# A change to a kernel

A Trainium2 kernel in raw Bass. Each change is traced through the code before it is run; then its result is given, and at the end why.

## The inputs

From the reference program:

~~~python
kernel_name = 'mk_xattn_ffn_d4_seqx_r4_b75f92'
~~~

The reference program's inputs, by name, type and shape:

~~~text
x: float32 [4, 512, 256]
ctx_1024: float32 [4, 1601, 256]
L0_xattn_wq_w: float32 [256, 256]
L0_xattn_wk_w: float32 [256, 256]
L0_xattn_wv_w: float32 [256, 256]
L0_xattn_dense_w: float32 [256, 256]
L0_xattn_wq_b: float32 [256]
L0_xattn_wk_b: float32 [256]
L0_xattn_wv_b: float32 [256]
L0_xattn_dense_b: float32 [256]
L0_ffn_Wg: float32 [256, 8]
L0_ffn_We: float32 [8, 256, 256]
L0_ffn_be: float32 [8, 256]
L1_xattn_Wq: float32 [256, 256]
L1_xattn_bq: float32 [256]
L1_xattn_Wk: float32 [256, 256]
L1_xattn_bk: float32 [256]
L1_xattn_Wv: float32 [256, 256]
L1_xattn_bv: float32 [256]
L1_xattn_Wo: float32 [256, 256]
L1_xattn_bo: float32 [256]
L1_ffn_W_router: float32 [256, 4]
L1_ffn_W1: float32 [4, 256, 1024]
L1_ffn_b1: float32 [4, 1024]
L1_ffn_Wo: float32 [1024, 256]
L1_ffn_bo: float32 [256]
L1_ffn_ln_gamma: float32 [256]
L1_ffn_ln_beta: float32 [256]
L2_xattn_Wq: float32 [256, 256]
L2_xattn_Wk: float32 [256, 256]
L2_xattn_Wv: float32 [256, 256]
L2_xattn_Wo: float32 [256, 256]
L2_ffn_w_shared_in: float32 [256, 512]
L2_ffn_w_shared_out: float32 [256, 256]
L2_ffn_w1_shared: float32 [256, 512]
L2_ffn_w2: float32 [8, 256, 256]
L2_ffn_w_gate: float32 [256, 8]
L2_ffn_gate_bias: float32 [8]
L3_xattn_Wq: float32 [256, 256]
L3_xattn_bq: float32 [256]
L3_xattn_Wk: float32 [256, 256]
L3_xattn_bk: float32 [256]
L3_xattn_Wv: float32 [256, 256]
L3_xattn_bv: float32 [256]
L3_xattn_Wo: float32 [256, 256]
L3_xattn_bo: float32 [256]
L3_ffn_W1: float32 [256, 128]
L3_ffn_b1: float32 [128]
L3_ffn_W2: float32 [128, 16]
L3_ffn_b2: float32 [16]
L3_ffn_Wg1: float32 [256, 128]
L3_ffn_bg1: float32 [128]
L3_ffn_Wg2: float32 [128, 1]
L3_ffn_bg2: float32 [1]
L3_ffn_expert_scales: float32 [16, 256]
L3_ffn_expert_biases: float32 [16, 256]
~~~

## The kernel

This version passes the check below. Parts that the changes do not touch are left out, as marked.

~~~python
from contextlib import ExitStack
import numpy as np
import concourse.bass as bass
from concourse import mybir
F32 = mybir.dt.float32
BF16 = mybir.dt.bfloat16
U32 = mybir.dt.uint32
ALU = mybir.AluOpType
ACT = mybir.ActivationFunctionType
AX = mybir.AxisListType
P = 128
BATCH, SEQ, DM = 4, 512, 256
CTX = 1601
HEADS, DH = 16, 16
TOK = BATCH * SEQ
TILES = TOK // P
KC = DM // P
BANK = 512
LN_EPS = 1e-5
GROUP = 4
GROUPS = HEADS // GROUP
KEY_CHUNKS = [(k, min(P, CTX - k)) for k in range(0, CTX, P)]
KEY_BLOCKS = [(k, min(BANK, CTX - k)) for k in range(0, CTX, BANK)]
MAX_SPLIT = 4
MAX_BLOCKS = [(CTX * i // MAX_SPLIT, CTX * (i + 1) // MAX_SPLIT - CTX * i // MAX_SPLIT) for i in range(MAX_SPLIT)]
K_PART = [0, 1, 2, 0, 1, 2, 0]
Q_PART = [0, 0, 0, 1, 1, 1, 2]
# ... lines 28 to 33 stand in the diff
        self.sem, self.n = sem, 0
def flat(needs):
    for t in needs:
        if isinstance(t, list):
            yield from flat(t)
        elif t is not None:
            yield t
class Queue:
    def __init__(self, engine, done):
        self.engine, self.done, self.items, self.passed = engine, done, [], {}
    def __call__(self, emit, *needs, done=None, by=1, signal=True):
        most = {}
        for count, value in flat(needs):
            most[count] = max(value, most.get(count, 0))
        waits = [(c, v) for c, v in most.items() if self.passed.get(c, 0) < v]
        self.passed.update(waits)
        count = (done or self.done) if signal else None
        if count:
            count.n += by
        self.items.append((waits, emit, count, by))
        return (count, count.n) if count else None
    def run(self, eng):
        for waits, emit, count, by in self.items:
# ... lines 57 to 59 left out
            if count:
                ins.then_inc(count.sem, by)
class Slot:
    def __init__(self, ap, count=None):
        self.ap, self.free, self.count = ap, [], count
class Ring:
    def __init__(self, slots):
        self.slots, self.at = slots, -1
# ... lines 68 to 74 stand in the diff
            sem_n[0] += 1
            return Count(top.enter_context(nc.semaphore(f"{name}_{sem_n[0]}")))
        pe = Queue("tensor", new_count("pe_done"))
        dve = Queue("vector", new_count("dve_done"))
        act = Queue("scalar", new_count("act_done"))
        pool = Queue("gpsimd", new_count("pool_done"))
# ... lines 81 to 83 left out
        def dma_count(name):
            c = new_count(name)
            dma_counts.append(c)
            return c
        def load(count, dst, src, *needs):
            return sp(lambda e: e.dma_start(dst, src), *needs, done=count, by=16)
        def fence():
            return [(q.done, q.done.n) for q in compute if q.done.n] + [(c, c.n) for c in dma_counts if c.n]
        def sbuf(scope, name, shape, dt=F32):
            sem_n[0] += 1
            return scope.enter_context(nc.sbuf_tensor(f"{name}_{sem_n[0]}", shape, dt))
# ... lines 95 to 98 left out
        ident = sbuf(top, "ident", [P, P])
# ... lines 100 to 106 left out
        psum = top.enter_context(nc.psum_tensor("psum", [P, 8, BANK], F32))
        banks = [Slot(psum[:, i, :]) for i in range(8)]
        def mm(dst, pairs, *needs, tile_position=None):
            for i, (lhsT, rhs) in enumerate(pairs):
                first, last = i == 0, i == len(pairs) - 1
                def emit(e, lhsT=lhsT, rhs=rhs, first=first, last=last):
                    if tile_position is None:
                        return e.matmul(dst, lhsT, rhs, start=first, stop=last)
# ... lines 115 to 122 stand in the diff
        identb_ready = pool(lambda e: e.tensor_copy(identb[:, :], ident[:, :]), ident_ready)
# ... lines 124 to 130 stand in the diff
            for t in range(TILES):
                a = dve(lambda e, t=t: e.bn_aggr(meanvar[:, t, :], stats[:, t, :]), s)
            v = dve(lambda e: e.tensor_scalar(veps[:, :], meanvar[:, :, 1], eps, None, ALU.add), a)
            sq = act(lambda e: e.activation(rstd[:, :], veps[:, :], ACT.Sqrt), v)
            r = dve(lambda e: e.reciprocal(rstd[:, :], rstd[:, :]), sq)
            n = dve(lambda e: e.tensor_tensor(ntmp[:, :], rstd[:, :], rstd[:, :], ALU.mult), r)
            n = dve(lambda e: e.tensor_tensor(ntmp[:, :], ntmp[:, :], veps[:, :], ALU.mult), n)
            n = dve(lambda e: e.tensor_scalar(ntmp[:, :], ntmp[:, :], -0.5, 1.5, ALU.mult, ALU.add), n)
            return dve(lambda e: e.tensor_tensor(rstd[:, :], rstd[:, :], ntmp[:, :], ALU.mult), n)
        def normed(dst, src, t, *needs):
            return dve(lambda e: e.tensor_scalar(dst, src, meanvar[:, t, 0:1], rstd[:, t:t + 1],
                                                 ALU.subtract, ALU.mult), *needs)
        def layer_norm(h, start):
            ready = layer_norm_stats(x, [state["x"], start], LN_EPS)
            ring = Ring(banks)
            hs = []
            whole = []
            for g in range(TILES // 4):
                tiles = []
# ... lines 150 to 152 left out
                for c in range(KC):
                    bank = ring.next()
                    for i in range(4):
                        tr = pe(lambda e, i=i, c=c, g=g, bank=bank: e.transpose(
# ... lines 157 to 162 left out
        def load_weight(scope, count, name, src, start):
            n_in, n_out = src.shape
            w = sbuf(scope, name, [P, n_in // P, n_out])
            return w, load(count, w[:, :, :], src.rearrange("(k p) n -> p k n", p=P), start)
        def load_columns(scope, count, name, src, start):
            n = src.shape[0]
            w = sbuf(scope, name, [P, n // P])
            return w, sp(lambda e: e.dma_start(w[:, :], src.rearrange("(k p) -> p k", p=P),
                                               allow_slow_non_contiguous=True), start, done=count, by=16)
        def load_rows(scope, count, name, src, start):
            n = src.shape[0]
            w = sbuf(scope, name, [P, n])
            return w, load(count, w[:, :], src.rearrange("(a n) -> a n", a=1).partition_broadcast(P), start)
        k_parts_dram = scratch("k_parts_dram", [2, HEADS, 3 * DH, CTX], BF16)
        q_parts_dram = scratch("q_parts_dram", [2, HEADS, PAIR_ROWS, SEQ], BF16)
# ... lines 178 to 206 stand in the diff
                ctxn = Slot(sbuf(sc, "ctxn", [P, GROUPS, SEQ]))
                mpart = Slot(sbuf(sc, "mpart", [P, 4 * GROUP, MAX_SPLIT]))
                mrow = sbuf(sc, "mrow", [P, 4 * GROUP])
# ... lines 210 to 243 stand in the diff
                for s in kst:
                    ones = pool(lambda e, s=s: e.memset(s.ap[96:P, :, :], 1.0), start, ones)
                    s.free = [ones]
# ... lines 247 to 325 stand in the diff
                        def step(i=i):
                            bank = misc.next()
                            chunks = KEY_CHUNKS[i:i + 2]
                            for j, (k0, kn) in enumerate(chunks):
                                t = mm(bank.ap[0:kn, j * DM:(j + 1) * DM],
                                       [(ctxT.ap[:, k, k0:k0 + kn], wv[:, k, :]) for k in range(KC)],
                                       S["ctx"], w_ready, bank.free)
                            n = len(chunks)
                            dst = slot.ap[0:kn, i:i + n, :, 0:DH]
                            src = bank.ap[0:kn, 0:n * DM].rearrange("p (c h d) -> p c h d", c=n, d=DH)
                            if biased:
                                rows = bv[0:kn, :].rearrange("p (h d) -> p h d", d=DH).unsqueeze(1)
                                rows = rows.to_broadcast([kn, n, HEADS, DH])
                                e = dve(lambda e: e.tensor_tensor(dst, src, rows, ALU.add), t, slot.free, w_ready)
                            else:
                                e = dve(lambda e: e.tensor_copy(dst, src), t, slot.free)
                            ctxT.free.append(t)
                            bank.free = [e]
                            S["v", b] = [e, slot.free]
                        steps.append(step)
                    return steps
                def load_unit(u):
# ... lines 348 to 358 stand in the diff
                        S["unit", u] = [t, q, list(ks.free)]
                        if g == GROUPS - 1:
                            S["kst_read", b] = [t, q]
                    return [step]
                def maxima(u):
                    ks, qs = kst[u % 3], qst[u % 3]
# ... lines 365 to 382 stand in the diff
                        a = dve(lambda e: e.tensor_scalar(mpb[:, 0, :], mrow[:, :], -1.0, None, ALU.mult), t,
                                S.get("mpb_free"))
                        a = dve(lambda e: e.scalar_tensor_tensor(out=mrest[:, :], in0=mrow[:, :], scalar=-1.0,
                                                                 in1=mpb[:, 0, :], op0=ALU.mult, op1=ALU.subtract), a)
                        a = dve(lambda e: e.tensor_copy(mpb[:, 1, :], mrest[:, :]), a)
                        a = dve(lambda e: e.tensor_tensor(mpb[:, 2, :], mrest[:, :], mpb[:, 1, :], ALU.subtract), a)
                        S["mparts", u] = a
                    def turn():
                        bank = misc.next()
                        rows = MAX_ROWS * 4 * GROUP
# ... lines 393 to 398 left out
                        for i in range(MAX_ROWS):
                            d = load(mT.count, qs.ap[PAIR_ROWS + i:PAIR_ROWS + i + 1, :, :]
                                     .rearrange("p h (a q) -> p (h a) q", q=P),
                                     mT.ap[i * 4 * GROUP:(i + 1) * 4 * GROUP, :], c, qs.free, S["unit", u])
                        mT.free = [d]
                        S["maxrows", u] = d
                    return steps + [close, turn]
                def finish(u):
# ... lines 407 to 413 stand in the diff
                        acc.free = [t]
                        S["accs", u] = t
                    def denominators():
                        bank = misc.next()
                        for qt in range(SEQ // P):
                            t = mm(bank.ap[:, qt * GROUP:(qt + 1) * GROUP],
# ... lines 420 to 426 stand in the diff
                        bank = misc.next()
                        for qt in range(SEQ // P):
                            spread = rden.ap[:, qt * GROUP:(qt + 1) * GROUP, :].rearrange("p j r -> p (j r)")
                            t = mm(bank.ap[:, qt * P:(qt + 1) * P], [(spread, ident[:, :])],
                                   S["rden", u], bank.free)
                        r = dve(lambda e: e.tensor_tensor(ctxn.ap[:, g, :], accs.ap[:, :], bank.ap, ALU.mult),
                                t, ctxn.free)
                        rden.free, accs.free, bank.free = [t], [r], [r]
                        S["ctxn", b] = r
                    return [evacuate], ([denominators, divide] if softmax else [])
                def project(b):
                    steps = []
                    for t0 in range(0, SEQ // P, 2):
                        def step(t0=t0):
                            bank = misc.next()
                            for j in range(2):
                                q0 = (t0 + j) * P
                                t = mm(bank.ap[:, j * DM:(j + 1) * DM],
# ... lines 445 to 451 stand in the diff
                        steps.append(step)
                    return steps
                def attend(u):
                    b, g = divmod(u, GROUPS)
                    ks, qs = kst[u % 3], qst[u % 3]
# ... lines 457 to 536 stand in the diff
        def banks_free():
            for b in banks:
                b.free = fence()
        def iota_rows(sc, n, start):
            t32 = sbuf(sc, "iota_i", [P, n], mybir.dt.int32)
            t = sbuf(sc, "iota", [P, n])
            a = pool(lambda e: e.iota(t32[:, :], pattern=[[1, n]], base=0, channel_multiplier=0), start)
            return t, pool(lambda e: e.tensor_copy(t[:, :], t32[:, :]), a)
        def tokens_logits(dst, w, w_ready, hT_ready, n, bank, K=KC, lhs=None):
# ... lines 546 to 554 left out
        def softmax_rows(sc, v, n, ready, divide=True):
# ... lines 556 to 593 left out
        def ffn0():
            E = 8
            start = fence()
            banks_free()
            with ExitStack() as sc:
                W = dma_count("ffn0_w")
# ... lines 600 to 605 left out
                wg, w_ready = load_weight(sc, W, "wg", I["L0_ffn_Wg"], start)
                iota, iota_ready = iota_rows(sc, E, start)
                _, hT_ready = layer_norm(h, start)
# ... lines 609 to 624 left out
                ring = Ring(banks)
# ... lines 626 to 646 left out
        def autocorrelation():
# ... lines 648 to 651 left out
            with ExitStack() as sc:
                W = dma_count("l1x_w")
                h = sbuf(sc, "h", [P, TILES, DM])
                wq, _ = load_weight(sc, W, "wq", I["L1_xattn_Wq"], start)
                wk, _ = load_weight(sc, W, "wk", I["L1_xattn_Wk"], start)
                wv, _ = load_weight(sc, W, "wv", I["L1_xattn_Wv"], start)
                wo, _ = load_weight(sc, W, "wo", I["L1_xattn_Wo"], start)
                bq, _ = load_rows(sc, W, "bq", I["L1_xattn_bq"], start)
                bk, _ = load_rows(sc, W, "bk", I["L1_xattn_bk"], start)
                bv, _ = load_rows(sc, W, "bv", I["L1_xattn_bv"], start)
# ... lines 662 to 832 left out
        def ffn1():
            E, INNER = 4, 1024
# ... lines 835 to 837 left out
            with ExitStack() as sc:
                W = dma_count("ffn1_w")
# ... lines 840 to 917 left out
        def ffn2():
            E = 8
            start = fence()
            banks_free()
            with ExitStack() as sc:
                W = dma_count("ffn2_w")
# ... lines 924 to 931 left out
                wg, w_ready = load_weight(sc, W, "wg", I["L2_ffn_w_gate"], start)
                iota, iota_ready = iota_rows(sc, E, start)
                _, hT_ready = layer_norm(h, start)
                probs = sbuf(sc, "probs", [P, TILES, E])
# ... lines 936 to 945 left out
                ring = Ring(banks)
# ... lines 947 to 987 left out
        def ffn3():
            E, RH = 16, 128
            start = fence()
            banks_free()
            with ExitStack() as sc:
                W = dma_count("ffn3_w")
# ... lines 994 to 1004 left out
                w_ready = load(W, sb_[:, 1, :], I["L3_ffn_expert_biases"], start)
                iota, iota_ready = iota_rows(sc, E, start)
                _, hT_ready = layer_norm(h, start)
                relu = sbuf(sc, "relu", [P, TOK])
                tanh = sbuf(sc, "tanh", [P, TOK])
                ring = Ring(banks)
# ... lines 1011 to 1037 left out
                ring = Ring(banks)
                store = dma_count("store")
                for t in range(TILES):
# ... lines 1041 to 1043 left out
                    a = dve(lambda e, t=t, bank=bank: e.tensor_tensor(h[:, t, :], h[:, t, :], bank.ap[:, 0:DM],
                                                                      ALU.mult), m)
                    a2 = dve(lambda e, t=t, bank=bank: e.tensor_tensor(x[:, t, :], x[:, t, :], bank.ap[:, DM:2 * DM],
                                                                       ALU.add), m)
                    a = dve(lambda e, t=t: e.tensor_tensor(x[:, t, :], x[:, t, :], h[:, t, :], ALU.add), a, a2)
                    bank.free = [a2]
                state["x"] = [a]
# ... lines 1051 to 1056 stand in the diff
                      state["x"])
        sp(lambda e: e.nop(), stored, signal=False)
        block = top.enter_context(nc.Block())
        @block.tensor
        def _(e):
            pe.run(e)
# ... lines 1063 to 1098 left out
def kernel(**inputs):
# ... lines 1100 to 1109 left out
    named, I = {}, {}
    for name, a in arrays.items():
        named[f"in_{name}"] = a
        I[name] = nc.dram_tensor(f"in_{name}", a.shape, _mybir.dt.from_np(a.dtype), kind="ExternalInput").ap()
# ... lines 1114 to 1117 left out
~~~

## The check

Each version is built for the chip and then run in the instruction-level simulator with its race detector on. The run must end, and the outputs must be finite and agree with the reference within bounds. A version can fail by a data race, a semaphore race, a deadlock, NaN or inf, wrong values, a read of memory that it has not written, or a refusal by the build. The simulator fills memory that was never written with NaN and refuses most reads of bytes that still belong to an earlier tile.

## Change 1, to the kernel above

~~~diff
--- before.py
+++ after.py
@@ -28,6 +28,8 @@
 PAIR_ROWS = DH * len(K_PART)
 MAX_ROWS = 3
 STACK = PAIR_ROWS + MAX_ROWS
+LEAD = 0.25
+BEHIND = 2
 VW = DH + 1
 class Count:
     def __init__(self, sem):
@@ -68,7 +70,12 @@
     def next(self):
         self.at += 1
         return self.slots[self.at % len(self.slots)]
-def build(nc, I, out, stop=99):
+def spread_over(steps, begin, end):
+    return [(begin + (i + 0.5) * (end - begin) / len(steps), step) for i, step in enumerate(steps)]
+def in_time(timed):
+    for _, _, step in sorted((time, n, step) for n, (time, step) in enumerate(timed)):
+        step()
+def build(nc, I, out):
     with ExitStack() as top:
         sem_n = [0]
         def new_count(name):
@@ -115,8 +122,10 @@
                     return e.matmul(dst, lhsT, rhs, start=first, stop=last, tile_position=tile_position)
                 token = pe(emit, *(needs if first else ()), signal=last)
             return token
-        x_in = dma_count("x_in")
-        x_ready = load(x_in, x[:, :, :], I["x"].rearrange("b s d -> (b s) d").rearrange("(t p) d -> p t d", p=P))
+        x_in = [dma_count(f"x_in{b}") for b in range(BATCH)]
+        def load_x():
+            state["x"] = [load(x_in[b], x[:, 4 * b:4 * b + 4, :], I["x"][b].rearrange("(t p) d -> p t d", p=P))
+                          for b in range(BATCH)]
         zero = pool(lambda e: e.memset(ident[:, :], 0.0))
         ident_ready = pool(lambda e: e.affine_select(out=ident[:, :], in_=ident[:, :], compare_op=ALU.not_equal,
                                                      fill=1.0, base=0, pattern=[[-1, P]], channel_multiplier=1), zero)
@@ -124,7 +133,7 @@
         zero = pool(lambda e: e.memset(sel_den[:, :], 0.0))
         sel_ready = pool(lambda e: e.affine_select(out=sel_den[:, :], in_=sel_den[:, :], compare_op=ALU.not_equal,
                                                    fill=1.0, base=-DH, pattern=[[-32, GROUP]], channel_multiplier=1), zero)
-        state = {"x": [x_ready]}
+        state = {}
         def layer_norm_stats(src, needs, eps):
             for t in range(TILES):
                 s = dve(lambda e, t=t: e.bn_stats(stats[:, t, :], src[:, t, :]), needs)
@@ -178,29 +187,42 @@
         def attention(tag, softmax, biased):
             start = fence()
             with ExitStack() as sc:
-                W = dma_count(f"{tag}_weights")
-                wk, _ = load_weight(sc, W, "wk", I[f"{tag}_wk"], start)
+                WK, W = dma_count(f"{tag}_key_weights"), dma_count(f"{tag}_weights")
+                ctxT = Slot(sbuf(sc, "ctxT", [P, KC, CTX]), dma_count(f"{tag}_ctx"))
+                wk, wk_ready = load_weight(sc, WK, "wk", I[f"{tag}_wk"], start)
+                if biased:
+                    bk, wk_ready = load_columns(sc, WK, "bk", I[f"{tag}_bk"], start)
+                S = {}
+                def load_ctx(b):
+                    def step():
+                        S["ctx"] = load(ctxT.count, ctxT.ap[:, :, :],
+                                        I["ctxT"][:, b, :].rearrange("(k p) s -> p k s", p=P), ctxT.free, start)
+                        ctxT.free = []
+                    return [step]
+                load_ctx(0)[0]()
+                if "x" not in state:
+                    load_x()
                 wq, _ = load_weight(sc, W, "wq", I[f"{tag}_wq"], start)
                 wv, _ = load_weight(sc, W, "wv", I[f"{tag}_wv"], start)
                 wo = sbuf(sc, "wo", [P, GROUPS, DM])
                 wo_zero = pool(lambda e: e.memset(wo[:, :, :], 0.0), start)
+                if biased:
+                    bq, _ = load_columns(sc, W, "bq", I[f"{tag}_bq"], start)
+                    bv, _ = load_rows(sc, W, "bv", I[f"{tag}_bv"], start)
+                    bo, _ = load_rows(sc, W, "bo", I[f"{tag}_bo"], start)
                 wo_src = I[f"{tag}_wo"].rearrange("(g j d) n -> j d g n", g=GROUPS, j=GROUP)
                 for j in range(GROUP):
                     w_ready = load(W, wo[32 * j:32 * j + DH, :, :], wo_src[j], wo_zero)
-                if biased:
-                    bk, _ = load_columns(sc, W, "bk", I[f"{tag}_bk"], start)
-                    bq, _ = load_columns(sc, W, "bq", I[f"{tag}_bq"], start)
-                    bv, _ = load_rows(sc, W, "bv", I[f"{tag}_bv"], start)
-                    bo, w_ready = load_rows(sc, W, "bo", I[f"{tag}_bo"], start)
-                ctxT = Slot(sbuf(sc, "ctxT", [P, KC, CTX]), dma_count(f"{tag}_ctx"))
                 kp = Slot(sbuf(sc, "kp", [P, KC, 3, CTX], BF16))
                 kp_stores = [dma_count(f"{tag}_kp{c}") for c in range(KC)]
-                qp = Slot(sbuf(sc, "qp", [P, KC, 3, SEQ], BF16), dma_count(f"{tag}_qp"))
+                qp = Slot(sbuf(sc, "qp", [P, KC, 3, SEQ], BF16))
+                qp_stores = [dma_count(f"{tag}_qp{c}") for c in range(KC)]
                 rest = Ring([Slot(sbuf(sc, "rest", [P, BANK])) for _ in range(2)])
                 vt = Ring([Slot(sbuf(sc, "vt", [P, len(KEY_CHUNKS), HEADS, VW])) for _ in range(2)])
                 kst = [Slot(sbuf(sc, "kst", [P, GROUP, CTX], BF16), dma_count(f"{tag}_kst{i}")) for i in range(3)]
                 qst = [Slot(sbuf(sc, "qst", [P, GROUP, SEQ], BF16), dma_count(f"{tag}_qst{i}")) for i in range(3)]
-                probs = Ring([Slot(sbuf(sc, "probs", [P, 2 * BANK])) for _ in range(5)])
+                probs_all = sbuf(sc, "probs", [P, 10, BANK])
+                probs = Ring([Slot(probs_all[:, i, :]) for i in range(10)])
                 accs = Slot(sbuf(sc, "accs", [P, BANK]))
                 rsmall = sbuf(sc, "rsmall", [P, 4 * GROUP])
                 rden = Slot(sbuf(sc, "rden", [P, 4 * GROUP, 32]))
@@ -210,34 +232,39 @@
                 mrest = sbuf(sc, "mrest", [P, 4 * GROUP])
                 mpb = sbuf(sc, "mpb", [P, MAX_ROWS, 4 * GROUP], BF16)
                 mT = Slot(sbuf(sc, "mT", [MAX_ROWS * 4 * GROUP, P], BF16), dma_count(f"{tag}_mT"))
-                s_slots = Ring([Slot(psum[:, 0:2, :].rearrange("p a n -> p (a n)")),
-                                Slot(psum[:, 2:4, :].rearrange("p a n -> p (a n)"))])
-                acc = Slot(psum[:, 4, :])
-                m_banks = Ring([Slot(psum[:, 5, :]), Slot(psum[:, 6, :])])
-                misc = Ring([Slot(psum[:, 7, :])] + ([] if softmax else [Slot(psum[:, 5, :]), Slot(psum[:, 6, :])]))
-                with ExitStack() as hsc:
-                    h = ctxn_view = None
-                    hrow = [Slot(probs.slots[i].ap[:, :].rearrange("p (t d) -> p t d", d=DM)) for i in range(4)]
-                    ready = layer_norm_stats(x, [state["x"], start], LN_EPS)
-                    ring = Ring(banks)
-                    hT_ready = []
-                    for g in range(TILES // 4):
-                        tiles = [normed(hrow[g].ap[:, i, :], x[:, 4 * g + i, :], 4 * g + i, ready, start)
-                                 for i in range(4)]
+                s_slots = Ring([Slot(psum[:, i, :]) for i in ((0, 1, 2) if softmax else (0, 1, 2, 4, 5))])
+                acc = Slot(psum[:, 3, :])
+                m_banks = Ring([Slot(psum[:, i, :]) for i in (4, 5, 6)])
+                misc = Ring([Slot(psum[:, 7, :])] + ([] if softmax else [Slot(psum[:, 6, :])]))
+                ready = layer_norm_stats(x, [state["x"], start], LN_EPS)
+                turn_banks = Ring(banks[0:3])
+                hT_ready = {}
+                normed_all = []
+                def normed_rows(g):
+                    return probs_all[:, 2 * g:2 * g + 2, :].rearrange("p n (t d) -> p (n t) d", d=DM)
+                for g in range(BATCH):
+                    rows = normed_rows(g)
+                    normed_all.append([normed(rows[:, i, :], x[:, 4 * g + i, :], 4 * g + i, ready, start)
+                                       for i in range(4)])
+                def turn_rows_of(g):
+                    def step():
+                        rows = normed_rows(g)
                         for c in range(KC):
-                            bank = ring.next()
+                            bank = turn_banks.next()
                             for i in range(4):
-                                tr = pe(lambda e, i=i, c=c, g=g, bank=bank: e.transpose(
-                                    bank.ap[:, i * P:(i + 1) * P], hrow[g].ap[:, i, c * P:(c + 1) * P], ident[:, :]),
-                                    tiles[i], ident_ready, start, bank.free)
+                                tr = pe(lambda e, i=i, c=c, bank=bank: e.transpose(
+                                    bank.ap[:, i * P:(i + 1) * P], rows[:, i, c * P:(c + 1) * P], ident[:, :]),
+                                    normed_all[g], ident_ready, start, bank.free)
                             dst = hT[:, c, g * BANK:(g + 1) * BANK]
                             bank.free = [act(lambda e, dst=dst, bank=bank: e.activation(dst, bank.ap, ACT.Copy), tr)]
-                        probs.slots[g].free = [tr]
-                        hT_ready.append(list(bank.free))
-                    ln_read = tiles[-1]
-                in_psum = hT_ready[-1]
-                for s in s_slots.slots + [acc] + m_banks.slots + misc.slots:
-                    s.free = list(in_psum)
+                        probs.slots[2 * g].free = probs.slots[2 * g + 1].free = [tr]
+                        hT_ready[g] = list(bank.free)
+                        for s in s_slots.slots[0:3]:
+                            s.free = list(bank.free)
+                    return [step]
+                ln_read = normed_all[-1][-1]
+                for s in [acc] + m_banks.slots + misc.slots + s_slots.slots:
+                    s.free = [start]
                 for b in banks:
                     b.free = []
                 ones = wo_zero
@@ -247,79 +274,74 @@
                 for s in vt.slots:
                     ones = pool(lambda e, s=s: e.memset(s.ap[:, :, :, DH:VW], 1.0), start, ones)
                     s.free = [ones]
-                if biased:
-                    bo_rows = bo[:, :].unsqueeze(1).to_broadcast([P, TILES, DM])
-                    x_biased = pool(lambda e: e.tensor_tensor(x[:, :, :], x[:, :, :], bo_rows, ALU.add),
-                                    ln_read, w_ready, ones)
-                    bq_scaled = dve(lambda e: e.tensor_scalar(bq[:, :], bq[:, :], DH ** -0.5, None, ALU.mult), w_ready)
-                else:
-                    x_biased, bq_scaled = ln_read, None
+                def add_output_bias():
+                    if biased:
+                        bo_rows = bo[:, :].unsqueeze(1).to_broadcast([P, TILES, DM])
+                        S["x_biased"] = pool(lambda e: e.tensor_tensor(x[:, :, :], x[:, :, :], bo_rows, ALU.add),
+                                             ln_read, w_ready, ones)
+                    else:
+                        S["x_biased"] = ln_read
                 acc.free = [dve(lambda e: e.memset(acc.ap, 0.0), acc.free)]
                 x_tokens = []
-                S = {}
-                def load_ctx(b):
-                    def step():
-                        S["ctx"] = load(ctxT.count, ctxT.ap[:, :, :],
-                                        I["ctxT"][:, b, :].rearrange("(k p) s -> p k s", p=P), ctxT.free, start)
-                        ctxT.free = []
-                    return [step]
-                def split(dst, part_slot, bank, n, bias, scale, mmt):
+                prelude = Ring(misc.slots + m_banks.slots)
+                def split(dst, part_slot, bank, n, bias, mmt):
                     r = rest.next()
                     v = r.ap[:, 0:n]
+                    src = bank.ap[:, 0:n]
                     if bias is None:
-                        r0 = act(lambda e: e.activation(v, bank.ap[:, 0:n], ACT.Copy, scale=scale), mmt, r.free)
+                        hi = act(lambda e: e.activation(dst(0), src, ACT.Copy), mmt, part_slot.free)
+                        r1 = dve(lambda e: e.tensor_tensor(v, src, dst(0), ALU.subtract), hi, r.free)
                     else:
-                        r0 = act(lambda e: e.activation(v, bank.ap[:, 0:n], ACT.Identity, bias=bias, scale=scale),
-                                 mmt, r.free, bq_scaled)
-                    bank.free = [r0]
-                    hi = dve(lambda e: e.tensor_copy(dst(0), v), r0, part_slot.free)
-                    r1 = dve(lambda e: e.tensor_tensor(v, v, dst(0), ALU.subtract), hi)
-                    mid = dve(lambda e: e.tensor_copy(dst(1), v), r1, part_slot.free)
-                    lo = pool(lambda e: e.tensor_tensor(dst(2), v, dst(1), ALU.subtract), mid, part_slot.free)
+                        hi = act(lambda e: e.activation(dst(0), src, ACT.Identity, bias=bias), mmt,
+                                 w_ready, part_slot.free)
+                        r1 = dve(lambda e: e.scalar_tensor_tensor(out=v, in0=src, scalar=bias, in1=dst(0),
+                                                                  op0=ALU.add, op1=ALU.subtract), hi, r.free)
+                    bank.free = [r1]
+                    mid = act(lambda e: e.activation(dst(1), v, ACT.Copy), r1)
+                    lo = pool(lambda e: e.tensor_tensor(dst(2), v, dst(1), ALU.subtract), mid)
                     r.free = [lo]
-                    return [hi, mid, lo]
-                def make_keys(b, c):
+                    return [mid, lo]
+                def make_keys(b, c, misc=misc):
                     steps = []
                     for k0, kn in KEY_BLOCKS:
                         def step(k0=k0, kn=kn):
                             bank = misc.next()
                             t = mm(bank.ap[:, 0:kn], [(wk[:, k, c * P:(c + 1) * P], ctxT.ap[:, k, k0:k0 + kn])
-                                                      for k in range(KC)], S["ctx"], w_ready, bank.free)
+                                                      for k in range(KC)], S["ctx"], wk_ready, bank.free)
                             ctxT.free.append(t)
                             S.setdefault(("kp", b, c), []).append(split(
                                 lambda part: kp.ap[:, c, part, k0:k0 + kn], kp, bank, kn,
-                                bk[:, c:c + 1] if biased else None, 1.0, t))
+                                bk[:, c:c + 1] if biased else None, t))
                         steps.append(step)
                     def store():
-                        last = None
-                        for part in range(3):
-                            dst = k_parts_dram[b % 2, 8 * c:8 * c + 8, part * DH:(part + 1) * DH, :]
-                            last = load(kp_stores[c], dst, kp.ap[:, c, part, :],
-                                        S[("kp", b, c)], S.get(("kst_read", b - 2)))
+                        dst = k_parts_dram[b % 2, 8 * c:8 * c + 8].rearrange("h (d a) t -> (h d) a t", a=3)
+                        last = load(kp_stores[c], dst, kp.ap[:, c, :, :],
+                                    S[("kp", b, c)], S.get(("kst_read", b - 2)))
                         S["k_stored", b, c] = last
                         kp.free = [last] if c == 0 else kp.free + [last]
                     return steps + [store]
-                def make_queries(b):
+                def make_queries(b, misc=misc):
                     steps = []
                     for c in range(KC):
                         def step(c=c):
                             bank = misc.next()
                             t = mm(bank.ap, [(wq[:, k, c * P:(c + 1) * P], hT[:, k, b * SEQ:(b + 1) * SEQ])
                                              for k in range(KC)], hT_ready[b], w_ready, bank.free)
-                            S.setdefault(("qp", b), []).append(split(
-                                lambda part: qp.ap[:, c, part, :], qp, bank, SEQ,
-                                bq[:, c:c + 1] if biased else None, DH ** -0.5, t))
+                            S["qp", b, c] = split(lambda part: qp.ap[:, c, part, :], qp, bank, SEQ,
+                                                  bq[:, c:c + 1] if biased else None, t)
                         steps.append(step)
-                    def store():
-                        for c in range(KC):
+                        def store(c=c):
                             for j, part in enumerate(Q_PART):
-                                dst = q_parts_dram[b % 2, 8 * c:8 * c + 8, j * DH:(j + 1) * DH, :]
-                                last = load(qp.count, dst, qp.ap[:, c, part, :], S[("qp", b)],
-                                            S.get(("kst_read", b - 2)))
-                        S["q_stored", b] = last
-                        qp.free = [last]
-                    return steps + [store]
-                def make_values(b):
+                                first, step_ = divmod(j, 3)
+                                rows = slice(3 * DH * first + step_, min(3 * DH * (first + 1), PAIR_ROWS),
+                                             3 if first < 2 else 1)
+                                last = load(qp_stores[c], q_parts_dram[b % 2, 8 * c:8 * c + 8, rows, :],
+                                            qp.ap[:, c, part, :], S["qp", b, c], S.get(("kst_read", b - 2)))
+                            S["q_stored", b, c] = last
+                            qp.free = [last] if c == 0 else qp.free + [last]
+                        steps.append(store)
+                    return steps
+                def make_values(b, misc=misc):
                     slot = vt.slots[b % 2]
                     steps = []
                     for i in range(0, len(KEY_CHUNKS), 2):
@@ -348,11 +370,11 @@
                     b, g = divmod(u, GROUPS)
                     def step():
                         ks, qs = kst[u % 3], qst[u % 3]
-                        stored = [S["k_stored", b, 4 * g // 8], S["q_stored", b]]
+                        stored = [S["k_stored", b, 4 * g // 8], S["q_stored", b, 4 * g // 8]]
                         src = k_parts_dram[b % 2, 4 * g:4 * g + 4, :, :].rearrange("h r t -> r h t")
                         load(ks.count, ks.ap[0:48, :, :], src, stored, ks.free)
                         load(ks.count, ks.ap[48:96, :, :], src, stored, ks.free)
-                        t = load(ks.count, ks.ap[96:PAIR_ROWS, :, :], src[0:DH], stored, ks.free)
+                        t = load(ks.count, ks.ap[96:PAIR_ROWS, :, :], src[0:3 * DH:3], stored, ks.free)
                         q = load(qs.count, qs.ap[0:PAIR_ROWS, :, :],
                                  q_parts_dram[b % 2, 4 * g:4 * g + 4, :, :].rearrange("h r t -> r h t"),
                                  stored, qs.free)
@@ -365,18 +387,18 @@
                     steps = []
                     for h in range(GROUP):
                         for qt in range(SEQ // P):
-                            def step(h=h, qt=qt):
-                                row = h * (SEQ // P) + qt
-                                for i, (k0, kn) in enumerate(MAX_BLOCKS):
+                            row = h * (SEQ // P) + qt
+                            for i, (k0, kn) in enumerate(MAX_BLOCKS):
+                                def step(h=h, qt=qt, row=row, i=i, k0=k0, kn=kn):
                                     bank = m_banks.next()
                                     t = mm(bank.ap[:, 0:kn], [(qs.ap[0:PAIR_ROWS, h, qt * P:(qt + 1) * P],
                                                                ks.ap[0:PAIR_ROWS, h, k0:k0 + kn])],
                                            S["unit", u], bank.free)
-                                    r = dve(lambda e, bank=bank, kn=kn, i=i: e.tensor_reduce(
-                                        mpart.ap[:, row, i:i + 1], bank.ap[:, 0:kn], AX.X, ALU.max), t, mpart.free)
+                                    r = dve(lambda e: e.tensor_reduce(mpart.ap[:, row, i:i + 1], bank.ap[:, 0:kn],
+                                                                      AX.X, ALU.max), t, mpart.free)
                                     bank.free = [r]
-                                S["max", u] = r
-                            steps.append(step)
+                                    S["max", u] = r
+                                steps.append(step)
                     def close():
                         t = dve(lambda e: e.tensor_reduce(mrow[:, :], mpart.ap[:, :, :], AX.X, ALU.max), S["max", u])
                         mpart.free = [t]
@@ -407,7 +429,7 @@
                     b, g = divmod(u, GROUPS)
                     def evacuate():
                         if softmax:
-                            t = dve(lambda e: e.tensor_copy(accs.ap[:, :], acc.ap), S["acc", u], accs.free)
+                            t = act(lambda e: e.activation(accs.ap[:, :], acc.ap, ACT.Copy), S["acc", u], accs.free)
                         else:
                             t = dve(lambda e: e.tensor_copy(ctxn.ap[:, g, :], acc.ap), S["acc", u], ctxn.free)
                             S["ctxn", b] = t
@@ -420,7 +442,7 @@
                                    [(accs.ap[:, qt * P:(qt + 1) * P], sel_den[:, :])], S["accs", u], sel_ready, bank.free)
                         r = dve(lambda e: e.reciprocal(rsmall[:, :], bank.ap[:, 0:4 * GROUP]), t, rden.free)
                         bank.free = [r]
-                        r = dve(lambda e: e.tensor_copy(
+                        r = pool(lambda e: e.tensor_copy(
                             rden.ap[:, :, :], rsmall[:, :].unsqueeze(2).to_broadcast([P, 4 * GROUP, 32])), r)
                         S["rden", u] = r
                     def divide():
@@ -445,7 +467,7 @@
                                        [(ctxn.ap[:, g, q0:q0 + P], wo[:, g, :]) for g in range(GROUPS)],
                                        S["ctxn", b], w_ready, bank.free)
                             rows = x[:, 4 * b + t0:4 * b + t0 + 2, :].rearrange("p t d -> p (t d)")
-                            a = dve(lambda e: e.tensor_tensor(rows, rows, bank.ap, ALU.add), t, x_biased)
+                            a = dve(lambda e: e.tensor_tensor(rows, rows, bank.ap, ALU.add), t, S["x_biased"])
                             bank.free = [a]
                             x_tokens.append(a)
                             ctxn.free = [t]
@@ -457,80 +479,69 @@
                     rows = STACK if softmax else PAIR_ROWS
                     steps = []
                     made = {}
-                    def scores(kc, pair):
+                    def scores(kc, h):
                         k0, kn = KEY_CHUNKS[kc]
                         slot, p = s_slots.next(), probs.next()
-                        for i in range(2):
-                            h = 2 * pair + i
-                            t = mm(slot.ap[0:kn, i * BANK:(i + 1) * BANK],
-                                   [(ks.ap[0:rows, h, k0:k0 + kn], qs.ap[0:rows, h, :])],
-                                   S["unit", u], S.get(("maxrows", u)), slot.free)
+                        t = mm(slot.ap[0:kn, :], [(ks.ap[0:rows, h, k0:k0 + kn], qs.ap[0:rows, h, :])],
+                               S["unit", u], S.get(("maxrows", u)), slot.free)
                         a = act(lambda e: e.activation(p.ap[0:kn, :], slot.ap[0:kn, :],
-                                                       ACT.Exp if softmax else ACT.Sigmoid), t, p.free)
+                                                       ACT.Exp if softmax else ACT.Sigmoid, scale=DH ** -0.5),
+                                t, p.free)
                         slot.free = [a]
-                        made[kc, pair] = (p, a)
-                        if kc == len(KEY_CHUNKS) - 1 and pair == 1:
+                        made[kc, h] = (p, a)
+                        if kc == len(KEY_CHUNKS) - 1 and h == GROUP - 1:
                             ks.free, qs.free = [t], [t]
                     def values(kc):
                         k0, kn = KEY_CHUNKS[kc]
                         for h in range(GROUP):
-                            p, a = made[kc, h // 2]
+                            p, a = made[kc, h]
                             lhsT = vt.slots[b % 2].ap[0:kn, kc, GROUP * g + h, :]
-                            rhs = p.ap[0:kn, (h % 2) * BANK:(h % 2 + 1) * BANK]
-                            dst = acc.ap[32 * h:32 * h + VW, :]
+                            dst, rhs = acc.ap[32 * h:32 * h + VW, :], p.ap[0:kn, :]
                             t = pe(lambda e, dst=dst, lhsT=lhsT, rhs=rhs, h=h: e.matmul(
                                 dst, lhsT, rhs, start=kc == 0, stop=kc == len(KEY_CHUNKS) - 1,
-                                tile_position=(0, 32 * h)), a, S["v", b], acc.free)
+                                tile_position=(0, 32 * h)), a, made[kc, GROUP - 1][1], S["v", b], acc.free)
                             p.free = [t]
                         S["acc", u] = t
                         if g == GROUPS - 1:
                             vt.slots[b % 2].free = [t]
                     for kc in range(len(KEY_CHUNKS)):
-                        steps.append(lambda kc=kc: scores(kc, 0))
-                        steps.append(lambda kc=kc: scores(kc, 1))
-                        if kc:
-                            steps.append(lambda kc=kc: values(kc - 1))
+                        for h in range(GROUP):
+                            steps.append(lambda kc=kc, h=h: scores(kc, h))
+                            if kc and h == BEHIND:
+                                steps.append(lambda kc=kc: values(kc - 1))
                     steps.append(lambda: values(len(KEY_CHUNKS) - 1))
                     return steps
-                def interleave(main, side):
-                    done = 0
-                    for i, step in enumerate(main):
-                        step()
-                        want = (i + 1) * len(side) // len(main)
-                        while done < want:
-                            side[done]()
-                            done += 1
                 UNITS = BATCH * GROUPS
-                side = load_ctx(0) + make_keys(0, 0) + make_queries(0) + load_unit(0) + load_unit(1)
-                side += make_keys(0, 1) + make_values(0) + load_ctx(1)
-                if softmax:
-                    side += maxima(0)
-                for step in side:
-                    step()
+                timed = spread_over(make_keys(0, 0, prelude), -3.5, -2.5)
+                timed += spread_over(turn_rows_of(0), -3, -3)
+                timed += spread_over(make_queries(0, prelude), -2.4, -2.2)
+                timed += spread_over(load_unit(0), -2.1, -2.1)
+                timed += spread_over(make_keys(0, 1, prelude), -2, -1.6)
+                timed += spread_over([s for g in range(1, BATCH) for s in turn_rows_of(g)], -1.6, -1.5)
+                timed += spread_over(make_values(0, Ring(misc.slots + s_slots.slots)), -1.5, -0.3)
+                timed += spread_over(load_unit(1), -1.2, -1.2)
+                timed += spread_over(load_ctx(1), -0.25, -0.25)
+                timed += spread_over([add_output_bias], -0.2, -0.2)
+                for b in range(BATCH):
+                    first = b * GROUPS
+                    if b + 1 < BATCH:
+                        timed += spread_over(make_queries(b + 1), first + 0.05, first + 0.4)
+                        timed += spread_over(make_keys(b + 1, 0), first + 0.9, first + 1.7)
+                        timed += spread_over(make_keys(b + 1, 1), first + 1.8, first + 2.5)
+                        timed += spread_over(make_values(b + 1), first + 2.5, first + 3.8)
+                    if b + 2 < BATCH:
+                        timed += spread_over(load_ctx(b + 2), first + 3.85, first + 3.85)
+                    timed += spread_over(project(b), first + GROUPS + 0.45, first + GROUPS + 0.95)
                 for u in range(UNITS):
-                    b, g = divmod(u, GROUPS)
-                    side = []
+                    timed += spread_over(attend(u), u, u + 1)
+                    evacuate, divide = finish(u)
+                    timed += spread_over(evacuate, u + 1, u + 1)
+                    timed += spread_over(divide, u + 1.1, u + 1.4) if divide else []
+                    if softmax:
+                        timed += spread_over(maxima(u), u - 1 - LEAD if u else -1.2, u - LEAD)
                     if u + 2 < UNITS:
-                        side += load_unit(u + 2)
-                    if u:
-                        side += finish(u - 1)[1]
-                        if g == 0:
-                            side += project(b - 1)
-                    if b + 1 < BATCH:
-                        if g == 0:
-                            side += make_queries(b + 1) + make_keys(b + 1, 0)
-                        if g == 1:
-                            side += make_keys(b + 1, 1)
-                        if g == 2:
-                            side += make_values(b + 1)
-                            if b + 2 < BATCH:
-                                side += load_ctx(b + 2)
-                    if softmax and u + 1 < UNITS:
-                        side += maxima(u + 1)
-                    interleave(attend(u), side)
-                    finish(u)[0][0]()
-                for step in finish(UNITS - 1)[1] + project(BATCH - 1):
-                    step()
+                        timed += spread_over(load_unit(u + 2), u + 0.02, u + 0.02)
+                in_time(timed)
                 for b in banks:
                     b.free = [(dve.done, dve.done.n), (act.done, act.done.n)]
                 state["x"] = x_tokens
@@ -1051,6 +1062,8 @@
         layers = [lambda: attention("L0", True, True), ffn0, autocorrelation, ffn1,
                   lambda: attention("L2", False, False), ffn2, lambda: attention("L3", True, True), ffn3]
         for n in LAYERS:
+            if n and "x" not in state:
+                load_x()
             layers[n]()
         store = new_count("store")
         stored = load(store, out.rearrange("b s d -> (b s) d").rearrange("(t p) d -> p t d", p=P), x[:, :, :],
~~~

### Trace

1. The hunks, in order.
- New `LEAD`, `BEHIND`, `spread_over` and `in_time`: steps are emitted sorted by time, then by index.
- `x` loads on four semaphores through `load_x`; the key weights get their own `WK`.
- `ctxT` moves up, and the `qp` stores are counted per `c`.
- `probs` becomes ten [P, 512] slots over one buffer.
- PSUM is redealt: `s_slots` 0,1,2 (plus 4,5 without softmax), `acc` 3, `m_banks` 4,5,6, `misc` 7 (plus 6 without softmax). Transposes use `banks[0:3]`.
- A new `prelude` ring serves the first keys and queries. `split` reads PSUM from ACT and then from DVE, and the score scale moves into the activation.
- The DRAM layout of the key parts interleaves, and query rows follow it. Maxima steps get finer, some copies change engine, scores go head by head, and a timetable replaces `interleave`.

2. Do keys and queries still pair row for row? Keys store `"h (d a) t -> (h d) a t"`, so row 3d+a holds part a of dimension d. Queries with j=0 give rows 0,3..45; j=5 gives first=1, step_=2, rows 50,53..95; j=6 gives rows 96..111 with stride 1. `kst` rows 48:96 repeat rows 0:48, and 96:112 come from `src[0:3 * DH:3]`, part 0. The parts are Q 0,0,0,1,1,1,2 against K 0,1,2,0,1,2,0, matching `K_PART` and `Q_PART`. Queries and their bias are unscaled and `scale=DH ** -0.5` covers the whole exponent, max rows included. Values agree.

3. Does the timetable ever use a key of `S` before it exists? Keys(0,0) run at -3.4, -3.2, -3.0, -2.8, with the store at -2.6. Turn 0 is at -3.0, after the third key step because its index is higher. Queries and their stores lie between -2.4 and -2.2, and `load_unit(0)` is at -2.1. For a middle trip, `load_unit(4)` at 2.02 follows the key store for b=1 before 1.7. At the end, `project(3)` starts after 16.45 and the last `divide` is before 16.4. Every lookup finds its token.

4. Can a wait on `qp_stores[1]` meet increments of the next batch? `load_unit(2)` at 0.02 makes SP wait on batch 0's total before the batch 1 queries at 0.05 and later. `load_unit(3)` at 1.02 asks the same value, which `passed` already covers, so no wait is emitted. Key stores for c=1 of batch 1 come after 1.8. This closes.

5. New operands. `split` reads PSUM on ACT and DVE, one PSUM tensor per DVE instruction, and Pool reads only `v` and `dst(1)` in SBUF. The Pool copy to `rden` reads `rsmall`, also SBUF. Both `accs` evacuation and score activations are on ACT, which may read PSUM. `mid` has no `part_slot.free`, but `hi` took that wait earlier on the same queue. All legal.

6. Are the softmax layers' rings distinct? `Ring(misc.slots + m_banks.slots)` is banks 7,4,5,6, four objects for four banks. `make_values(0, ...)` uses 7,0,1,2, and every turn sets `s_slots.slots[0:3]` free lists to its last ACT token. The last turn is near -1.517 and the first values step near -1.414. Normalized rows in `probs_all` are released by the transpose token. L0 and L3 hold here.

7. And in L2, which is `attention("L2", False, False)`? There `misc` is `[Slot(psum[:, 7, :]), Slot(psum[:, 6, :])]`, while `m_banks` builds its own Slots for 4,5,6. So `prelude` is 7, 6 (call it 6a), 4, 5, 6 again (6b): two objects for one bank with separate `free` lists. Which uses land there?
- Keys(0,0), blocks 0..3: 7, 6a, 4, 5.
- Queries(0), c=0: 6b; c=1: 7.
- Keys(0,1), blocks 0..3: 6a, 4, 5, 6b.

8. First reuse: query c=0 writes 6b after key block 1 used 6a. Its wait is `hT_ready[0]`, an ACT token of turn 0. On the ACT queue turn 0 follows the third key step, hence follows block 1's `mid`, which waited for its DVE `r1`. ACT is strict FIFO in the Trainium skill's TensorE page, so the block 1 readers are finished. This reuse is ordered by accident.

9. Second reuse: key(0,1) block 0 writes 6a after query c=0 used 6b. The needs are `S["ctx"], wk_ready, bank.free`. The first two were passed by earlier keys on PE. `bank.free` of 6a is still block 1's `[r1]` from keys(0,0), long satisfied. The readers of query c=0, its ACT `hi` and DVE `r1`, are recorded only in 6b's list.

10. Does another PE wait in between imply them? PE's instructions between the two are the query c=1 matmuls on bank 7, needing `hT_ready[0]`, `w_ready` and bank 7's free token, the `r1` of key block 0. None follows query c=0's split. The stores and `load_unit(0)` go on SP and add nothing to PE. So PE may overwrite psum[:, 6, :] while ACT or DVE still reads query c=0 from it. The PSUM page of the Trainium skill says that a TensorE write and a ScalarE or VectorE read of one bank and quadrant at once is a collision, and that hardware does not stall for it.

11. The other doubled banks: `s_slots` 4 and 5 in L2 begin with `[start]` and are taken by the values ring. Turns 1 to 3 come before that, with six transposed banks over three slots. Waits on their ACT tokens pull PE past the ACT work of keys(0,1), `mid` included. Those reuses close.

12. Weighing: layout, timetable, operands and softmax rings hold. The unordered pair in L2 is present in the instruction graph on every build: a PE write of bank 6 for key(0,1) block 0 against the `split` reads of query c=0. No deadlock or build refusal was found ahead of it. The forecast is a data race on PSUM bank 6.

Verdict before the run: it fails with a data race (chance of passing: 7 in 100).

### Result

The version failed with a data race.

~~~text
PsumBankConflict: PSUM bank conflict (core 0): Activation READ(psum) and the earlier PE WRITE(psum) both use PSUM bank 6, partitions 0-31, and nothing orders them: the earlier instruction is PE instruction #4278 and engine Activation is only synchronized with PE instructions through #4274.
Prior Instruction I-6442 :  PE Matmult out=[dt.float32@psum_set+3072:[[4096, 128], [1, 512]]] in=[dt.float32@ctxT_155_set+1601:[[3202, 128], [1, 512]], dt.float32@wk_157_set+384:[[512, 128], [1, 128]]] start_tensor_calc=False stop_tensor_calc=True tile_size=(128, 128) tile_position=(0, 0)  update:S[pe_done_1]++1
Current Instruction I-24070 : ACT Activation wait:S[pe_done_1]>=3418 out=[dt.bfloat16@qp_164_set:[[3072, 128], [1, 512]]] in=[dt.float32@psum_set+3072:[[4096, 128], [1, 512]], 0, 1, 0] func=ActivationFunctionType.Copy  update:S[act_done_3]++1
~~~

## Trying a fix

Steps 7, 9 and 10 found it. I-6442 is the PE write of keys(0,1) block 0 (wk offset 384, ctxT offset 1601). I-24070 is the `hi` of query c=0 (qp offset 0). Both use bank 6 at offset 3072, through two Slots. Banks 4 and 5 are doubled likewise.

~~~diff
--- before.py
+++ after.py
@@ -233,8 +233,9 @@
                 mpb = sbuf(sc, "mpb", [P, MAX_ROWS, 4 * GROUP], BF16)
                 mT = Slot(sbuf(sc, "mT", [MAX_ROWS * 4 * GROUP, P], BF16), dma_count(f"{tag}_mT"))
-                s_slots = Ring([Slot(psum[:, i, :]) for i in ((0, 1, 2) if softmax else (0, 1, 2, 4, 5))])
-                acc = Slot(psum[:, 3, :])
-                m_banks = Ring([Slot(psum[:, i, :]) for i in (4, 5, 6)])
-                misc = Ring([Slot(psum[:, 7, :])] + ([] if softmax else [Slot(psum[:, 6, :])]))
+                bank_slots = [Slot(psum[:, i, :]) for i in range(8)]
+                s_slots = Ring([bank_slots[i] for i in ((0, 1, 2) if softmax else (0, 1, 2, 4, 5))])
+                acc = bank_slots[3]
+                m_banks = Ring(bank_slots[4:7])
+                misc = Ring([bank_slots[7]] + ([] if softmax else [bank_slots[6]]))
                 ready = layer_norm_stats(x, [state["x"], start], LN_EPS)
                 turn_banks = Ring(banks[0:3])
~~~

One Slot per bank makes keys(0,1) block 0 wait for the `r1` of query c=0, which follows its `hi`. Bank 6 still stands twice in L2's `prelude`, harmlessly, since each step leaves its token before the next begins. Banks 4 and 5 carry their tokens into values and scores. The waits name only steps already emitted, so no cycle arises, and softmax layers are unchanged. A later fault in L2 or L3 that this one hid is the remaining risk. Chance of passing: 88 in 100.

The patched version passed the check.

The check passes, so the conflict on bank 6 is gone; the patched version was not run on a chip. The patch cures the fault. It gives up no part of the change, and each added wait protects a real reuse. Banks 4 and 5, whose reuses the turn waits already ordered, got one Slot each in the same hunk; no run tested that alone. `turn_banks` still has its own objects for banks 0 to 2, covered by the tokens that each turn copies into `s_slots`.

## Why change 1 failed

A `free` list protects a bank only if every user of the bank goes through the same Slot, or the tokens are copied to the other Slot, or another wait or an explicit drain gives the order. Before the change `misc` and `m_banks` already held separate objects for banks 5 and 6 without softmax, but banks were taken from `m_banks` only in `maxima`, which runs only under softmax. The joined `prelude` ring was the first to take both.

The PSUM page of the Trainium skill decides the chip: a TensorE write with a ScalarE read on one bank and quadrant raises `PSUM_COLLISION` with wrong data, so harm is possible there whenever they overlap (not run).

The trace in hindsight. The cause was reached before the run. Steps 7, 9 and 10 decided it, and they hold. Step 11 is incomplete: it tests banks 4 and 5 but not 6a, which the values ring also takes after key block 3 used 6b; the same turn waits cover that reuse. Steps 9 to 12 also miss a second unordered reuse, so step 12 is wrong to name a single pair: keys(0,1) block 3 writes 6b after block 0 used 6a, while 6b's list holds only the `r1` of query c=0, and the waits of blocks 1 and 2 on banks 4 and 5 name only readers of keys(0,0). The shared Slot orders this reuse too. The failure did not test the doubt closed in step 2. The patched version keeps the code of steps 2 to 5 and the ring orders of step 6, and its pass bears them out under the check. The reuse in step 8 is no longer ordered by accident there, since the query now also waits on the shared Slot's token. No deciding step rested on left-out lines.

To carry over. When a change joins or redeals rings of slots that carry their own `free` lists, look in each configuration for memory that stands under two slot objects. Such a pair is safe if the tokens are carried from one object to the other or another wait or an explicit drain orders each reuse, so walk the steps until the memory recurs and ask what the new writer waits on.
